# A change to a kernel

A Trainium2 kernel in raw Bass. Each change is traced through the code before it is run; then its result is given, and at the end why.

## The inputs

From the reference program:

~~~python
kernel_name = 'mk_gnn_preln_d4_gnn_r32_1f10a5'
~~~

The reference program's inputs, by name, type and shape:

~~~text
x: float32 [3125, 32]
src: int32 [53125]
dst: int32 [53125]
edge_attr_16: float32 [53125, 16]
edge_type_20: int32 [53125]
L0_gnn_V1: float32 [8, 32, 32]
L0_gnn_a1: float32 [20, 8]
L0_gnn_loop1: float32 [32, 32]
L0_gnn_b1: float32 [32]
L0_gnn_V2: float32 [8, 32, 32]
L0_gnn_a2: float32 [20, 8]
L0_gnn_loop2: float32 [32, 32]
L0_gnn_b2: float32 [32]
L2_gnn_W1f: float32 [80, 64]
L2_gnn_b1f: float32 [64]
L2_gnn_W2f: float32 [64, 32]
L2_gnn_b2f: float32 [32]
L2_gnn_W1b: float32 [80, 64]
L2_gnn_b1b: float32 [64]
L2_gnn_W2b: float32 [64, 32]
L2_gnn_b2b: float32 [32]
L2_gnn_W1n: float32 [64, 64]
L2_gnn_b1n: float32 [64]
L2_gnn_W2n: float32 [64, 32]
L2_gnn_b2n: float32 [32]
L3_gnn_Wq: float32 [32, 32]
L3_gnn_Wk: float32 [32, 32]
L3_gnn_Wv: float32 [32, 32]
L3_gnn_Wo: float32 [32, 32]
~~~

## The kernel

This version passes the check below. Parts that the changes do not touch are left out, as marked.

~~~python
from contextlib import ExitStack
import concourse.bass as bass
from concourse import mybir
ALU = mybir.AluOpType
ACT = mybir.ActivationFunctionType
F32 = mybir.dt.float32
BF16 = mybir.dt.bfloat16
F16 = mybir.dt.float16
I32 = mybir.dt.int32
U32 = mybir.dt.uint32
AX_X = mybir.AxisListType.X
P = 128
N = 3125
E = 53125
R = 20
NBASIS = 8
F = 32
FE = 16
HID = 64
HEADS, DH = 4, 8
LN_EPS = 1e-5
NB = (N + P - 1) // P
NP_ = NB * P
LAST = N - (NB - 1) * P
# ... lines 25 to 32 stand in the diff
assert EC % (SG * SB) == 0
QJ = (NB // 4) * P + LAST
NEG = -1.0e30
OW = F + HEADS
BANK = 512
class Steps:
    def __init__(self, eng, sem, base=0):
        self.eng, self.sem, self.base, self.count = eng, sem, base, 0
    def done(self, instruction):
# ... lines 42 to 47 stand in the diff
        return stack.enter_context(nc.sbuf_tensor(name, shape, dt))
    def ps(stack, name, shape, dt=F32):
        return stack.enter_context(nc.psum_tensor(name, shape, dt))
    taken = []
    def sem(stack, name):
        taken.append(stack.enter_context(nc.semaphore(name)))
        return taken[-1]
# ... lines 55 to 65 left out
    with ctx:
        d = {
            "sorted": nc.dram_tensor("sorted_edges", (T * P, REC), F32, kind="Internal").ap(),
            "messages": nc.dram_tensor("message_table", (NP_ * R, F), F32, kind="Internal").ap(),
            "nodes": nc.dram_tensor("node_table", (NP_, F), F32, kind="Internal").ap(),
            "kv": nc.dram_tensor("kv_table", (NP_, 2 * F), F32, kind="Internal").ap(),
# ... lines 72 to 99 left out
def sort_edges(nc, a, s, d, sb, ps, sem):
    with ExitStack() as st:
        stage = sb(st, "stage", [EP, EC, REC])
# ... lines 103 to 107 left out
        with ExitStack() as st2:
# ... lines 109 to 137 left out
            with nc.Block() as block:
# ... lines 139 to 175 left out
                def _(dve):
# ... lines 177 to 202 left out
                    dve.tensor_tensor(off[:], off[:], run[:, 0:NB], ALU.subtract).then_inc(cols, 1)
# ... lines 204 to 237 left out
        with ExitStack() as st2:
            sbuf = [sb(st2, f"scatter_rows{g}", [EP, SG, REC]) for g in range(SB)]
            ibuf = [sb(st2, f"scatter_index{g}", [EP, SG], U32) for g in range(SB)]
# ... lines 241 to 245 left out
            with nc.Block() as block:
# ... lines 247 to 262 left out
                def _(act):
                    def copies(i, first):
                        for g in range(SB):
                            if not first:
                                act.wait_ge(sent[g], i * (16 * SG))
                            act.copy(sbuf[g][:], stage[:, bass.ds((i * SB + g) * SG, SG), :]).then_inc(rows_ready, 1)
# ... lines 269 to 273 left out
                def _(dve):
                    def copies(i, first):
                        for g in range(SB):
                            if not first:
                                dve.wait_ge(sent[g], i * (16 * SG))
                            dve.tensor_copy(ibuf[g][:], row[:, bass.ds((i * SB + g) * SG, SG)]).then_inc(index_ready, 1)
# ... lines 280 to 289 left out
    with ExitStack() as st:
        f = sb(st, "index_scratch", [P, T])
        back = sem(st, "records_back")
        vs = sem(st, "index_steps")
# ... lines 294 to 305 left out
def norm_vector(dve, s, v, ln_var, ln_std):
# ... lines 307 to 314 left out
    dve.tensor_scalar(stat[:, 1, :], stat[:, 0, :], 1.0 / F, LN_EPS, ALU.mult, ALU.add).then_inc(ln_var, 1)
    dve.wait_ge(ln_std, 1)
    v.done(dve.reciprocal(stat[:, 3, :], stat[:, 2, :]))
    v.done(dve.scalar_tensor_tensor(out=h3, in0=c3, scalar=0.0, in1=bc(3), op0=ALU.max, op1=ALU.mult))
# ... lines 319 to 321 left out
def transpose_nodes(pe, s, pt, h_ready, turned, taken):
    pe.wait_ge(h_ready, 1)
    for c in range((NB + 3) // 4):
# ... lines 325 to 329 left out
        last.then_inc(turned, 1)
def copy_transposed(eng, copy, s, pt, turned, taken):
    for c in range((NB + 3) // 4):
        n = min(4 * P, NP_ - 4 * P * c)
        eng.wait_ge(turned, c + 1)
        copy(s["hT"][0:F, 4 * P * c:4 * P * c + n], pt[c % 2][0:F, 0:n]).then_inc(taken, 1)
TURNS = (NB + 3) // 4
def table_stage(nc, a, s, d, sb, ps, sem, st, layer):
# ... lines 338 to 344 left out
    py = [[ps(st, f"p_message{layer}{i}{j}", [P, BANK]) for j in range(2)] for i in range(2)]
    x_in, x_zeroed, w_in, wstep, w_ready = (sem(st, f"{n}{layer}") for n in ("x_in", "x_zeroed", "w_in", "wsteps", "w_ready"))
    h_ready, vs, ln_var, ln_std = (sem(st, f"{n}{layer}") for n in ("h_ready", "vsteps", "ln_var", "ln_std"))
    turned, taken, made = (sem(st, f"{n}{layer}") for n in ("turned", "taken", "messages_made"))
    got = [sem(st, f"message_copied{layer}{j}") for j in range(2)]
    out = [sem(st, f"message_out{layer}{i}") for i in range(2)]
    def sp_part(sp):
        sp.dma_start(V[:], a[f"L0_gnn_V{layer}"].rearrange("b i o -> i b o")).then_inc(w_in, 16)
        sp.dma_start(coef[:], a[f"L0_gnn_a{layer}"].rearrange("(z r) b -> z (r b)", z=1)
                     .to_broadcast([F, R * NBASIS])).then_inc(w_in, 16)
# ... lines 355 to 364 left out
    def pool_part(pool):
# ... lines 366 to 375 left out
        pool.sem_inc(w_ready, 1)
    def dve_part(dve):
# ... lines 378 to 383 left out
        dve.sem_inc(h_ready, 1)
# ... lines 385 to 390 left out
    def act_part(act):
        if layer == 1:
            norm_scalar(act, s, ln_var, ln_std)
        for b in range(NB):
# ... lines 395 to 397 left out
            act.copy(y[b % 2][:, half:2 * half], py[b % 2][1][:, 0:half]).then_inc(got[1], 1)
# ... lines 399 to 406 left out
                    pe.wait_ge(got[j], b - 1)
            for j in range(2):
                last = pe.matmul(py[b % 2][j][:, 0:half], s["hT"][0:F, b * P:(b + 1) * P],
                                 w2[:, j * half:(j + 1) * half], start=True, stop=True)
            last.then_inc(made, 1)
# ... lines 412 to 430 stand in the diff
                                out=rows[b][:, t, :], out_offset=None, in_=table,
                                in_offset=bass.IndirectOffsetOnAxis(ap=ibuf[b][:, t:t + 1], axis=0))\
# ... lines 433 to 441 stand in the diff
                            last = dve.tensor_scalar(hot[b][:, t, :], s["iota"][:],
                                                     s["rec"][:, bass.ds(g * G + t, 1), DSTL], None, ALU.is_equal)
# ... lines 444 to 458 stand in the diff
                                             start=False, stop=True, skip_group_check=True)
                        last.then_inc(used, 1)
            if "sp" in parts:
                @block.sync
                def _(sp):
# ... lines 464 to 468 left out
def relational_layers(nc, a, s, d, sb, ps, sem):
    def layer(k, after):
        with ExitStack() as st0:
# ... lines 472 to 484 left out
            add_up_pass(nc, s, sb, ps, sem, f"rel{k}", d["messages"], s["idx_msg"], init, after)
# ... lines 486 to 502 left out
def residual_norm(nc, s, d, sb, ps, sem, tag, acc):
    with ExitStack() as st:
        vs, ln_var, ln_std, h_ready, h_out = (sem(st, f"{n}_{tag}") for n in
                                              ("res_steps", "ln_var", "ln_std", "h_ready", "h_out"))
        with nc.Block() as block:
            @block.vector
            def _(dve):
# ... lines 510 to 512 left out
                dve.sem_inc(h_ready, 1)
# ... lines 514 to 522 left out
def sum_layer(nc, a, s, d, sb, ps, sem):
    with ExitStack() as st0:
        zeros = sb(st0, "sum_zeros", [1, BANK])
        zeroed = sem(st0, "sum_zeroed")
        def init(st, acc):
            def pe_part(pe):
                pe.wait_ge(zeroed, 1)
# ... lines 530 to 533 left out
        with nc.Block() as block:
            @block.vector
            def _(dve):
                dve.memset(zeros[:], 0.0).then_inc(zeroed, 1)
# ... lines 538 to 541 left out
def flow_layer(nc, a, s, d, sb, ps, sem):
    XW = 2 * F + FE + 1
    with ExitStack() as st:
        W1 = sb(st, "flow_w1", [XW, 2 * HID])
        W2 = sb(st, "flow_w2", [2 * HID, 2 * F])
        b2 = sb(st, "flow_b2", [P, 2 * F])
# ... lines 548 to 555 left out
        w_in, w_zero = sem(st, "flow_weights_in"), sem(st, "flow_w2_zeroed")
        with ExitStack() as st2:
            iotaj = sb(st2, "iota_j", [P, QJ], F16)
            srcj = sb(st2, "source_j", [P, T])
            qm = sb(st2, "source_q_mask", [P, T, 4], BF16)
# ... lines 561 to 588 stand in the diff
                    w1f, w1b = a["L2_gnn_W1f"], a["L2_gnn_W1b"]
                    for rows, frm, bwd in ((0, F, 0), (F, 0, F)):
                        sp.dma_start(W1[rows:rows + F, 0:HID], w1f[frm:frm + F, :]).then_inc(w_in, 16)
                        sp.dma_start(W1[rows:rows + F, HID:2 * HID], w1b[bwd:bwd + F, :]).then_inc(w_in, 16)
                    sp.dma_start(W1[2 * F:2 * F + FE, 0:HID], w1f[2 * F:2 * F + FE, :]).then_inc(w_in, 16)
                    sp.dma_start(W1[2 * F:2 * F + FE, HID:2 * HID], w1b[2 * F:2 * F + FE, :]).then_inc(w_in, 16)
                    sp.dma_start(W1[XW - 1:XW, 0:HID], to_row(a["L2_gnn_b1f"], HID)).then_inc(w_in, 16)
                    sp.dma_start(W1[XW - 1:XW, HID:2 * HID], to_row(a["L2_gnn_b1b"], HID)).then_inc(w_in, 16)
                    sp.dma_start(b2[:, 0:F], to_row(a["L2_gnn_b2f"], F).to_broadcast([P, F])).then_inc(w_in, 16)
                    sp.dma_start(b2[:, F:2 * F], to_row(a["L2_gnn_b2b"], F).to_broadcast([P, F])).then_inc(w_in, 16)
# ... lines 599 to 603 left out
                    sp.dma_start(W2[0:HID, 0:F], a["L2_gnn_W2f"]).then_inc(w_in, 16)
                    sp.dma_start(W2[HID:2 * HID, F:2 * F], a["L2_gnn_W2b"]).then_inc(w_in, 16)
# ... lines 606 to 611 left out
                def _(dve):
                    v = Steps(dve, vs)
                    dve.memset(W2[:], 0.0).then_inc(w_zero, 1)
# ... lines 615 to 623 left out
                    v.done(dve.tensor_scalar(si2[:], si2[:], 3, None, ALU.bitwise_and))
                    v.done(dve.tensor_copy(sf[:], si2[:]))
                    for q in range(4):
                        dve.scalar_tensor_tensor(out=qm[:, :, q], in0=sf[:], scalar=float(q), in1=s["rec"][:, :, ONE],
                                                 op0=ALU.is_equal, op1=ALU.mult)
# ... lines 629 to 669 stand in the diff
                        v.done(dve.tensor_tensor(rest[b][:], mb, parts[b][:, :, 0, :], ALU.subtract))
                        v.done(dve.tensor_copy(parts[b][:, :, 1, :], rest[b][:]))
                        assert v.count == MS
                        dve.tensor_tensor(parts[b][:, :, 2, :], rest[b][:], parts[b][:, :, 1, :], ALU.subtract)\
                            .then_inc(msg_ready, 1)
                        dve.wait_ge(msg_ready, g + 1)
                        for k in range(3):
                            last = dve.tensor_tensor(
                                S[b][:, :, k, :].rearrange("p t (q f) -> p t q f", q=4),
# ... lines 679 to 784 stand in the diff
            px = [ps(st2, f"p_node{i}", [P, BANK]) for i in range(2)]
            po = ps(st2, "p_node_out", [P, 2 * BANK])
            vs, b_ready, b_turned, b_taken, t_turned, t_taken, h_done, h_ready, o_done, ln_var, ln_std, x_ready, h_out = (
                sem(st2, f"node_{n}") for n in ("steps", "back_ready", "back_turned", "back_taken", "turned", "taken",
                                                "hidden_done", "hidden_ready", "out_done", "ln_var", "ln_std",
                                                "x_ready", "h_out"))
            with nc.Block() as block:
                @block.vector
                def _(dve):
                    v = Steps(dve, vs)
                    dve.tensor_copy(back[:], accB[:, 0:QJ]).then_inc(b_ready, 1)
# ... lines 796 to 802 left out
                    for c in range(TURNS):
                        n = min(4, NB - 4 * c) * P
                        dve.wait_ge(t_turned, c + 1)
                        if c >= 2:
                            dve.wait_ge(h_done, c - 1)
                        dve.tensor_copy(FT[c % 2][:, 0:n], px[c % 2][0:2 * F, 0:n]).then_inc(t_taken, 1)
                    dve.wait_ge(o_done, 1)
# ... lines 810 to 813 left out
                def _(act):
                    for c in range(TURNS):
                        n = min(4, NB - 4 * c) * P
                        act.wait_ge(h_done, c + 1)
# ... lines 818 to 824 left out
                def _(pe):
# ... lines 826 to 840 left out
                    for c in range(TURNS):
# ... lines 842 to 847 left out
                        pe.matmul(po[0:HID, (c % 2) * BANK:(c % 2) * BANK + n], Wn1[:], FT[c % 2][:, 0:n],
                                  start=True, stop=True).then_inc(h_done, 1)
# ... lines 850 to 854 left out
                    last.then_inc(o_done, 1)
def attention_layer(nc, a, s, d, out, sb, ps, sem):
    with ExitStack() as st:
        q = sb(st, "att_q", [P, NB * F])
        Wo = sb(st, "att_wo", [F, F])
        tmax = sb(st, "tile_max", [P, T, HEADS])
        O = sb(st, "tile_sums", [P, T, OW])
        w_in = sem(st, "att_weights_in")
        with ExitStack() as st2:
# ... lines 864 to 867 left out
            turned, taken, q_done, q_taken, kv_out, kv_taken, h_ready, w_sent = (
                sem(st2, f"att_{n}") for n in
                ("turned", "taken", "qkv_done", "q_taken", "kv_out", "kv_taken", "h_ready", "w_sent"))
            with nc.Block() as block:
# ... lines 872 to 881 left out
                def _(dve):
                    dve.sem_inc(h_ready, 1)
# ... lines 884 to 894 left out
                def _(pe):
# ... lines 896 to 898 left out
                    for c in range(TURNS):
                        if c >= 2:
                            pe.wait_ge(q_taken, c - 1)
                            pe.wait_ge(kv_taken, c - 1)
                        for b in range(4 * c, min(4 * c + 4, NB)):
                            last = pe.matmul(pp[c % 2][:, 3 * F * (b % 4):3 * F * (b % 4 + 1)],
# ... lines 905 to 924 stand in the diff
            pP = ps(st2, "p_att_parts", [P, 2 * BANK], BF16)
            pR = [ps(st2, f"p_att_scores{t}", [P, BANK]) for t in range(G)]
            pO = ps(st2, "p_att_sums", [P, BANK])
            (indexed, hot_ready, go, ot_done, ot_copied, q_done, vs, parts_ready, parts_turned, parts_copied,
             score_done, max_ready, rows_done, gap_ready, e_ready, msg_ready, o_done, o_copied, pre, max_kept, go_pe) = (
                sem(st2, f"attp_{n}") for n in
# ... lines 931 to 937 stand in the diff
                    pool.memset(pick[:], 0.0).then_inc(pre, 1)
                    pool.wait_ge(pre, 1)
                    n = 1
                    for k in range(3):
                        for t in range(G):
                            v = pick[:, t * HEADS:(t + 1) * HEADS, :]
                            pool.affine_select(out=v, in_=v, compare_op=ALU.not_equal, fill=1.0,
                                               base=-((t * 3 + k) * HEADS), pattern=[[-1, HEADS], [0, P]],
                                               channel_multiplier=1).then_inc(pre, 1)
# ... lines 947 to 960 stand in the diff
                                    out=KV[b][:, t, :], out_offset=None, in_=d["kv"],
                                    in_offset=bass.IndirectOffsetOnAxis(ap=ibuf[b][:, t:t + 1], axis=0))\
# ... lines 963 to 978 stand in the diff
                        v.done(dve.tensor_reduce(sc[b][:].rearrange("p t h -> p (t h)"),
                                                 prod[:].rearrange("p t (h e) -> p (t h) e", e=DH), AX_X, ALU.add))
# ... lines 981 to 1041 stand in the diff
                            c = pe.snap(regs[t], min_val=0, max_val=(NB - 1) * F)
# ... lines 1043 to 1054 stand in the diff
                            pe.matmul(r, s["identb"][:], away[b][:, t, :].unsqueeze(1).to_broadcast([P, HEADS, P]),
                                      start=True, stop=False, skip_group_check=True)
                            for h in range(HEADS):
# ... lines 1058 to 1083 stand in the diff
            dblk = sb(st2, "tile_blocks", [1, T + 1])
            edge = sb(st2, "block_edges", [1, 2 * T])
            m1 = sb(st2, "max_so_far", [P, HEADS, T])
            m2 = sb(st2, "max_of_block", [P, HEADS, T])
            w = sb(st2, "tile_weight", [P, T, HEADS])
# ... lines 1089 to 1095 left out
            vs, e_ready, rep, gap, wexp, weighed, summed, att_ready, turned, taken, o_done, x_ready, x_out = (
                sem(st2, f"join_{n}") for n in ("steps", "edges_ready", "replicated", "gap_ready", "exp_ready",
# ... lines 1098 to 1101 left out
            with nc.Block() as block:
                @block.vector
                def _(dve):
# ... lines 1105 to 1111 left out
                    dve.tensor_copy(edge[:, T:2 * T - 1], edge[:, 1:T]).then_inc(e_ready, 1)
# ... lines 1113 to 1123 left out
                    dve.tensor_tensor(w[:], tmax[:], m2[:].rearrange("p h t -> p t h"), ALU.subtract).then_inc(gap, 1)
                    dve.wait_ge(wexp, 1)
                    for lo in range(0, T, T // 2):
# ... lines 1127 to 1129 left out
                        dve.tensor_tensor(O[:, sl, F:OW], O[:, sl, F:OW], w[:, sl], ALU.mult).then_inc(weighed, 1)
# ... lines 1131 to 1138 left out
                    for c in range(TURNS):
                        n = min(4, NB - 4 * c) * P
                        dve.wait_ge(turned, c + 1)
                        dve.tensor_copy(aT[:, 4 * P * c:4 * P * c + n], pe_[c % 2][0:F, 0:n]).then_inc(taken, 1)
                    dve.wait_ge(o_done, 1)
                    dve.tensor_tensor(s["x"][:], po[:, 0:NB * F], s["x"][:], ALU.add).then_inc(x_ready, 1)
                @block.scalar
                def _(act):
                    act.wait_ge(gap, 1)
                    act.activation(w[:], w[:], ACT.Exp).then_inc(wexp, 1)
                @block.tensor
                def _(pe):
# ... lines 1151 to 1155 left out
                    regs = [pe.alloc_register(f"join_col{t}") for t in range(G)]
# ... lines 1157 to 1168 left out
                    for c in range(TURNS):
# ... lines 1170 to 1174 left out
                        last.then_inc(turned, 1)
# ... lines 1176 to 1179 left out
                    last.then_inc(o_done, 1)
# ... lines 1181 to 1205 left out
~~~

## The check

Each version is built for the chip and then run in the instruction-level simulator with its race detector on. The run must end, and the outputs must be finite and agree with the reference within bounds. A version can fail by a data race, a semaphore race, a deadlock, NaN or inf, wrong values, a read of memory that it has not written, or a refusal by the build. The simulator fills memory that was never written with NaN and refuses most reads of bytes that still belong to an earlier tile.

## Change 1, to the kernel above

~~~diff
--- before.py
+++ after.py
@@ -25,8 +25,10 @@
 EP, EC = 125, 425
 assert EP * EC == E
 G = 4
-T = ((E - NB) // P + NB + 2 * G - 1) // (2 * G) * (2 * G)
+BUFS = 4
+T = ((E - NB) // P + NB + BUFS * G - 1) // (BUFS * G) * (BUFS * G)
 NG = T // G
+ROUNDS = NG // BUFS
 ONE, DSTL, SRC, TYPE, REC = FE, FE + 1, FE + 2, FE + 3, FE + 4
 SG = 5
 SB = 5
@@ -42,6 +44,18 @@
         instruction.then_inc(self.sem, 1)
         self.count += 1
         self.eng.wait_ge(self.sem, self.base + self.count)
+def pipeline(eng, step, lag):
+    for k in range(BUFS):
+        step(0, k)
+    with eng.Fori(1, ROUNDS) as i:
+        for k in range(BUFS):
+            step(i, k)
+    for k in range(lag):
+        step(ROUNDS, k)
+def stage(function, i, k, behind, *more):
+    i, k = i + (k - behind) // BUFS, (k - behind) % BUFS
+    if not isinstance(i, int) or 0 <= i < ROUNDS:
+        function(i, i * BUFS + k, k, *more)
 def build(nc, a, out):
     ctx = ExitStack()
     def sb(stack, name, shape, dt=F32):
@@ -412,19 +426,19 @@
     return {"sp": sp_part, "pool": pool_part, "dve": dve_part, "act": act_part, "pe": pe_part}
 def add_up_pass(nc, s, sb, ps, sem, name, table, index, init, finish):
     with ExitStack() as st:
-        rows = [sb(st, f"{name}_rows{b}", [P, G, F]) for b in range(2)]
-        ibuf = [sb(st, f"{name}_index{b}", [P, G], U32) for b in range(2)]
-        hot = [sb(st, f"{name}_onehot{b}", [P, G, P]) for b in range(2)]
+        rows = [sb(st, f"{name}_rows{b}", [P, G, F]) for b in range(BUFS)]
+        ibuf = [sb(st, f"{name}_index{b}", [P, G], U32) for b in range(BUFS)]
+        hot = [sb(st, f"{name}_onehot{b}", [P, G, P]) for b in range(BUFS)]
         acc = ps(st, f"{name}_acc", [P, 2 * BANK])
-        gathered = [sem(st, f"{name}_gathered{b}") for b in range(2)]
+        gathered = [sem(st, f"{name}_gathered{b}") for b in range(BUFS)]
         indexed, hot_ready, used, go = (sem(st, f"{name}_{n}") for n in ("indexed", "onehot_ready", "used", "waits"))
         parts = init(st, acc)
         with nc.Block() as block:
             @block.gpsimd
             def _(pool):
-                with pool.Fori(0, NG // 2) as it:
-                    for b in range(2):
-                        pool.wait_ge(indexed, it * 2 + b + 1)
+                with pool.Fori(0, ROUNDS) as i:
+                    for b in range(BUFS):
+                        pool.wait_ge(indexed, i * BUFS + b + 1)
                         pool.sem_inc(go, 1)
                         for t in range(G):
                             pool.indirect_dma_start(
@@ -433,9 +447,9 @@
                                 .then_inc(gathered[b], 16)
             @block.vector
             def _(dve):
-                with dve.Fori(0, NG // 2) as it:
-                    for b in range(2):
-                        g = it * 2 + b
+                with dve.Fori(0, ROUNDS) as i:
+                    for b in range(BUFS):
+                        g = i * BUFS + b
                         dve.wait_ge(used, g + 1)
                         dve.tensor_copy(ibuf[b][:], index[:, bass.ds(g * G, G)]).then_inc(indexed, 1)
                         for t in range(G):
@@ -444,15 +458,15 @@
                         last.then_inc(hot_ready, 1)
             @block.tensor
             def _(pe):
-                pe.sem_inc(used, 2)
+                pe.sem_inc(used, BUFS)
                 parts["pe"](pe)
                 regs = [pe.alloc_register(f"{name}_col{t}") for t in range(G)]
-                with pe.Fori(0, NG // 2) as it:
-                    for b in range(2):
-                        g = it * 2 + b
+                with pe.Fori(0, ROUNDS) as i:
+                    for b in range(BUFS):
+                        g = i * BUFS + b
                         pe.load(regs, s["dcol"][0:1, 0, bass.ds(g * G, G)])
                         pe.wait_ge(hot_ready, g + 1)
-                        pe.wait_ge(gathered[b], it * (16 * G) + 16 * G)
+                        pe.wait_ge(gathered[b], i * (16 * G) + 16 * G)
                         for t in range(G):
                             col = pe.snap(regs[t], min_val=0, max_val=(NB - 1) * F)
                             last = pe.matmul(acc[:, bass.ds(col, F)], hot[b][:, t, :], rows[b][:, t, :],
@@ -561,28 +575,28 @@
             si = sb(st2, "source_int", [P, T], I32)
             si2 = sb(st2, "source_int2", [P, T], I32)
             sf = sb(st2, "source_q", [P, T])
-            ibuf = [sb(st2, f"flow_index{b}", [P, G], U32) for b in range(2)]
-            hot = [sb(st2, f"flow_onehot{b}", [P, G, P]) for b in range(2)]
-            X = [sb(st2, f"flow_x{b}", [P, G, XW]) for b in range(2)]
+            ibuf = [sb(st2, f"flow_index{b}", [P, G], U32) for b in range(BUFS)]
+            hot = [sb(st2, f"flow_onehot{b}", [P, G, P]) for b in range(BUFS)]
+            X = [sb(st2, f"flow_x{b}", [P, G, XW]) for b in range(BUFS)]
             OT = sb(st2, "flow_onehot_turned", [P, G, P])
             XT = sb(st2, "flow_x_turned", [XW, G * P])
             H = sb(st2, "flow_hidden", [2 * HID, G * P])
-            M = [sb(st2, f"flow_messages{b}", [P, G, 2 * F]) for b in range(2)]
-            rest = [sb(st2, f"flow_rest{b}", [P, G, F]) for b in range(2)]
-            parts = [sb(st2, f"flow_parts{b}", [P, G, 3, F], BF16) for b in range(2)]
-            S = [sb(st2, f"flow_by_q{b}", [P, G, 3, 4 * F], BF16) for b in range(2)]
-            J = [sb(st2, f"flow_onehot_j{b}", [P, G, QJ], BF16) for b in range(2)]
+            M = [sb(st2, f"flow_messages{b}", [P, G, 2 * F]) for b in range(BUFS)]
+            rest = [sb(st2, f"flow_rest{b}", [P, G, F]) for b in range(BUFS)]
+            parts = [sb(st2, f"flow_parts{b}", [P, G, 3, F], BF16) for b in range(BUFS)]
+            S = [sb(st2, f"flow_by_q{b}", [P, G, 3, 4 * F], BF16) for b in range(BUFS)]
+            J = [sb(st2, f"flow_onehot_j{b}", [P, G, QJ], BF16) for b in range(BUFS)]
             pOT = ps(st2, "p_onehot_turned", [P, BANK])
             pXT = ps(st2, "p_x_turned", [P, BANK])
             pH = ps(st2, "p_hidden", [P, BANK])
-            pQM = ps(st2, "p_dst_and_messages", [P, BANK])
+            pQ = ps(st2, "p_dst_rows", [P, BANK])
             (const, vs, indexed, hot_ready, used, go, ot_done, ot_copied, q_done, q_copied, ea_copied, xt_done,
-             xt_copied, h_done, hid_ready, m_done, ms, msg_ready, s_ready, pre, zeroed) = (
+             xt_copied, h_done, hid_ready, m_done, ms, msg_ready, s_ready, m_taken, j_ready) = (
                 sem(st2, f"flow_{n}") for n in
                 ("const", "steps", "indexed", "hot_ready", "used", "waits", "ot_done", "ot_copied", "q_done",
                  "q_copied", "ea_copied", "xt_done", "xt_copied", "h_done", "hid_ready", "m_done", "mstep",
-                 "msg_ready", "s_ready", "prepared", "zeroed"))
-            gathered = [sem(st2, f"flow_gathered{b}") for b in range(2)]
+                 "msg_ready", "s_ready", "m_taken", "j_ready"))
+            gathered = [sem(st2, f"flow_gathered{b}") for b in range(BUFS)]
             with nc.Block() as block:
                 @block.sync
                 def _(sp):
@@ -629,41 +643,40 @@
             with nc.Block() as block:
                 @block.gpsimd
                 def _(pool):
-                    with pool.Fori(0, NG // 2) as it:
-                        for b in range(2):
-                            pool.wait_ge(indexed, it * 2 + b + 1)
+                    with pool.Fori(0, ROUNDS) as i:
+                        for b in range(BUFS):
+                            pool.wait_ge(indexed, i * BUFS + b + 1)
                             pool.sem_inc(go, 1)
                             for t in range(G):
                                 pool.indirect_dma_start(
                                     out=X[b][:, t, 0:F], out_offset=None, in_=d["nodes"],
                                     in_offset=bass.IndirectOffsetOnAxis(ap=ibuf[b][:, t:t + 1], axis=0))\
                                     .then_inc(gathered[b], 16)
-                def gathered_count(g, b):
-                    return g * (8 * G) + (16 * G - b * 8 * G)
                 @block.vector
                 def _(dve):
-                    MS = 5
-                    def indices_and_onehots(g, b):
+                    MS = 4
+                    def indices_and_onehots(i, g, b):
                         dve.wait_ge(used, g + 1)
                         dve.tensor_copy(ibuf[b][:], s["idx_src"][:, bass.ds(g * G, G)]).then_inc(indexed, 1)
                         for t in range(G):
                             last = dve.tensor_scalar(hot[b][:, t, :], s["iota"][:],
                                                      s["rec"][:, bass.ds(g * G + t, 1), DSTL], None, ALU.is_equal)
                         last.then_inc(hot_ready, 1)
-                    def source_onehots(g, b):
-                        for t in range(G):
-                            dve.tensor_scalar(J[b][:, t, :], iotaj[:], srcj[:, bass.ds(g * G + t, 1)], None,
-                                              ALU.is_equal)
-                    def destination_rows(g, b):
+                    def source_onehots(i, g, b):
+                        for t in range(G):
+                            last = dve.tensor_scalar(J[b][:, t, :], iotaj[:], srcj[:, bass.ds(g * G + t, 1)], None,
+                                                     ALU.is_equal)
+                        last.then_inc(j_ready, 1)
+                    def destination_rows(i, g, b):
                         dve.wait_ge(q_done, g + 1)
-                        dve.tensor_copy(X[b][:, :, F:2 * F], pQM[:, 0:G * F].rearrange("p (t f) -> p t f", f=F))\
+                        dve.tensor_copy(X[b][:, :, F:2 * F], pQ[:, 0:G * F].rearrange("p (t f) -> p t f", f=F))\
                             .then_inc(q_copied, 1)
-                    def messages(g, b):
+                    def messages(i, g, b):
                         v = Steps(dve, ms, g * MS)
                         dve.wait_ge(m_done, g + 1)
-                        v.done(dve.tensor_tensor(
-                            M[b][:], pQM[:, G * F:3 * G * F].rearrange("p (t f) -> p t f", f=2 * F),
-                            b2[:].unsqueeze(1).to_broadcast([P, G, 2 * F]), ALU.add))
+                        dve.tensor_tensor(M[b][:], pH[:, 0:2 * G * F].rearrange("p (t f) -> p t f", f=2 * F),
+                                          b2[:].unsqueeze(1).to_broadcast([P, G, 2 * F]), ALU.add).then_inc(m_taken, 1)
+                        dve.wait_ge(m_taken, g + 2)
                         v.done(dve.tensor_scalar(M[b][:], M[b][:], 0.0, None, ALU.max))
                         mb = M[b][:, :, F:2 * F]
                         v.done(dve.tensor_copy(parts[b][:, :, 0, :], mb))
@@ -679,106 +692,91 @@
                                 parts[b][:, :, k, :].unsqueeze(2).to_broadcast([P, G, 4, F]),
                                 qm[:, bass.ds(g * G, G), :].unsqueeze(3).to_broadcast([P, G, 4, F]), ALU.mult)
                         last.then_inc(s_ready, 1)
-                    def head():
-                        indices_and_onehots(0, 0)
-                        indices_and_onehots(1, 1)
-                        source_onehots(0, 0)
-                        destination_rows(0, 0)
-                        messages(0, 0)
-                    def step(g, b):
-                        source_onehots(g + 1, 1 - b)
-                        destination_rows(g + 1, 1 - b)
-                        messages(g + 1, 1 - b)
-                        indices_and_onehots(g + 2, b)
-                    head()
-                    with dve.Fori(0, (NG - 2) // 2) as it:
-                        for k in range(2):
-                            step(it * 2 + k, k)
-                    source_onehots(NG - 1, 1)
-                    destination_rows(NG - 1, 1)
-                    messages(NG - 1, 1)
+                    def step(i, k):
+                        stage(messages, i, k, 2)
+                        stage(destination_rows, i, k, 1)
+                        stage(indices_and_onehots, i, k, 0)
+                        stage(source_onehots, i, k, 2)
+                    pipeline(dve, step, 2)
                 @block.scalar
                 def _(act):
-                    def group(g, b):
+                    def edges(i, g, b):
                         act.wait_ge(xt_done, g + 1)
                         act.copy(X[b][:, :, 2 * F:XW], s["rec"][:, bass.ds(g * G, G), 0:FE + 1]).then_inc(ea_copied, 1)
+                    def turned(i, g, b):
                         act.wait_ge(ot_done, g + 1)
                         act.copy(OT[:].rearrange("p t e -> p (t e)"), pOT[:]).then_inc(ot_copied, 1)
-                        act.wait_ge(xt_done, g + 3)
+                        act.wait_ge(xt_done, g + 1 + BUFS)
                         act.copy(XT[:], pXT[0:XW, :]).then_inc(xt_copied, 1)
                         act.wait_ge(h_done, g + 1)
                         act.activation(H[:], pH[:], ACT.Relu).then_inc(hid_ready, 1)
-                    with act.Fori(0, NG // 2) as it:
-                        for b in range(2):
-                            group(it * 2 + b, b)
+                    def step(i, k):
+                        stage(edges, i, k, 0)
+                        stage(turned, i, k, 0)
+                    pipeline(act, step, 0)
                 @block.tensor
                 def _(pe):
-                    regs = [[pe.alloc_register(f"flow_col{b}{t}") for t in range(G)] for b in range(2)]
+                    regs = [[pe.alloc_register(f"flow_col{b}{t}") for t in range(G)] for b in range(BUFS)]
                     def col(b, t):
                         return pe.snap(regs[b][t], min_val=0, max_val=(NB - 1) * F)
-                    def turn_onehots(g, b):
+                    def turn_onehots(i, g, b):
                         pe.wait_ge(hot_ready, g + 1)
                         for t in range(G):
                             last = pe.transpose(pOT[:, t * P:(t + 1) * P], hot[b][:, t, :], s["ident"][:])
                         last.then_inc(ot_done, 1)
-                    def pick_destinations(g, b):
+                    def pick_destinations(i, g, b):
                         pe.load(regs[b], s["dcol"][0:1, 0, bass.ds(g * G, G)])
                         pe.wait_ge(ot_copied, g + 1)
                         for t in range(G):
-                            last = pe.matmul(pQM[:, t * F:(t + 1) * F], OT[:, t, :], s["h"][:, bass.ds(col(b, t), F)],
+                            last = pe.matmul(pQ[:, t * F:(t + 1) * F], OT[:, t, :], s["h"][:, bass.ds(col(b, t), F)],
                                              start=True, stop=True)
                         last.then_inc(q_done, 1)
-                    def turn_inputs(g, b):
-                        pe.wait_ge(gathered[b], gathered_count(g, b))
+                    def turn_inputs(i, g, b):
+                        pe.wait_ge(gathered[b], i * (16 * G) + 16 * G)
                         pe.wait_ge(q_copied, g + 1)
                         pe.wait_ge(ea_copied, g + 1)
                         for t in range(G):
                             last = pe.transpose(pXT[0:XW, t * P:(t + 1) * P], X[b][:, t, :], s["ident"][:])
                         last.then_inc(xt_done, 1)
-                    def first_products(g, b):
+                    def first_products(i, g, b):
                         pe.wait_ge(xt_copied, g + 1)
+                        pe.wait_ge(m_taken, g + 1)
                         pe.matmul(pH[:], W1[:], XT[:], start=True, stop=True).then_inc(h_done, 1)
-                    def second_products(g, b):
+                    def second_products(i, g, b):
                         pe.wait_ge(hid_ready, g + 1)
                         for t in range(G):
-                            last = pe.matmul(pQM[:, (G + 2 * t) * F:(G + 2 * t + 2) * F], H[:, t * P:(t + 1) * P],
-                                             W2[:], start=True, stop=True)
+                            last = pe.matmul(pH[:, 2 * t * F:2 * (t + 1) * F], H[:, t * P:(t + 1) * P], W2[:],
+                                             start=True, stop=True)
                         last.then_inc(m_done, 1)
-                    def add_up(g, b, t):
+                    def add_up(i, g, b, t):
                         if t == 0:
                             pe.wait_ge(msg_ready, g + 1)
                         pe.matmul(accF[:, bass.ds(col(b, t), F)], hot[b][:, t, :], M[b][:, t, 0:F],
                                   start=False, stop=True, skip_group_check=True)
                         if t == 0:
                             pe.wait_ge(s_ready, g + 1)
+                            pe.wait_ge(j_ready, g + 1)
                         for k in range(3):
                             for lo, hi in ((0, BANK), (BANK, QJ)):
                                 last = pe.matmul(accB[:, lo:hi], S[b][:, t, k, :],
                                                  J[b][:, t, lo:hi], start=False, stop=True, skip_group_check=True)
                         if t == G - 1:
                             last.then_inc(used, 1)
-                    pe.sem_inc(used, 2)
-                    pe.sem_inc(xt_done, 2)
+                    pe.sem_inc(used, BUFS)
+                    pe.sem_inc(xt_done, BUFS)
+                    pe.sem_inc(m_taken, 1)
                     clear_acc(pe, s, zeros, [x[:, i * BANK:(i + 1) * BANK] for x in (accF, accB) for i in range(2)])
-                    for stage in (turn_onehots, pick_destinations, turn_inputs, first_products, second_products):
-                        stage(0, 0)
-                    def step(g, b):
-                        n, c = g + 1, 1 - b
-                        turn_onehots(n, c)
-                        add_up(g, b, 0)
-                        pick_destinations(n, c)
-                        add_up(g, b, 1)
-                        turn_inputs(n, c)
-                        add_up(g, b, 2)
-                        first_products(n, c)
-                        add_up(g, b, 3)
-                        second_products(n, c)
-                    with pe.Fori(0, (NG - 2) // 2) as it:
-                        for k in range(2):
-                            step(it * 2 + k, k)
-                    step(NG - 2, 0)
-                    for t in range(G):
-                        add_up(NG - 1, 1, t)
+                    def step(i, k):
+                        stage(turn_onehots, i, k, 0)
+                        stage(add_up, i, k, 2, 0)
+                        stage(pick_destinations, i, k, 0)
+                        stage(add_up, i, k, 2, 1)
+                        stage(turn_inputs, i, k, 0)
+                        stage(add_up, i, k, 2, 2)
+                        stage(first_products, i, k, 0)
+                        stage(add_up, i, k, 2, 3)
+                        stage(second_products, i, k, 0)
+                    pipeline(pe, step, 2)
         with ExitStack() as st2:
             FT = [sb(st2, f"flow_total_turned{i}", [2 * F, 4 * P]) for i in range(2)]
             HT = sb(st2, "node_hidden", [HID + 1, TURNS * 4 * P])
@@ -905,20 +903,20 @@
                                              s["hT"][0:F, b * P:(b + 1) * P], Wp[:], start=True, stop=True)
                         last.then_inc(q_done, 1)
         with ExitStack() as st2:
-            ibuf = [sb(st2, f"att_index{b}", [P, G], U32) for b in range(2)]
-            hot = [sb(st2, f"att_onehot{b}", [P, G, P]) for b in range(2)]
-            KV = [sb(st2, f"att_kv_rows{b}", [P, G, 2 * F]) for b in range(2)]
-            OT = [sb(st2, f"att_onehot_turned{b}", [P, G, P]) for b in range(2)]
-            away = [sb(st2, f"att_mask{b}", [P, G, P], BF16) for b in range(2)]
+            ibuf = [sb(st2, f"att_index{b}", [P, G], U32) for b in range(BUFS)]
+            hot = [sb(st2, f"att_onehot{b}", [P, G, P]) for b in range(BUFS)]
+            KV = [sb(st2, f"att_kv_rows{b}", [P, G, 2 * F]) for b in range(BUFS)]
+            OT = [sb(st2, f"att_onehot_turned{b}", [P, G, P]) for b in range(BUFS)]
+            away = [sb(st2, f"att_mask{b}", [P, G, P], BF16) for b in range(BUFS)]
             prod = sb(st2, "att_products", [P, G, F])
-            sc = [sb(st2, f"att_scores{b}", [P, G, HEADS]) for b in range(2)]
+            sc = [sb(st2, f"att_scores{b}", [P, G, HEADS]) for b in range(BUFS)]
             rest = sb(st2, "att_scores_rest", [P, G, HEADS])
             part = sb(st2, "att_score_parts", [P, G, 3, HEADS], BF16)
-            partT = [sb(st2, f"att_parts_turned{b}", [3 * G * HEADS, P], BF16) for b in range(2)]
+            partT = [sb(st2, f"att_parts_turned{b}", [3 * G * HEADS, P], BF16) for b in range(BUFS)]
             pick = sb(st2, "att_pick", [3 * G * HEADS, G * HEADS, P], BF16)
             gap = sb(st2, "att_gap", [P, G, HEADS])
-            msg = [sb(st2, f"att_messages{b}", [P, G, OW]) for b in range(2)]
-            tm = [sb(st2, f"att_tile_max{b}", [P, G, HEADS]) for b in range(2)]
+            msg = [sb(st2, f"att_messages{b}", [P, G, OW]) for b in range(BUFS)]
+            tm = [sb(st2, f"att_tile_max{b}", [P, G, HEADS]) for b in range(BUFS)]
             negb = sb(st2, "att_mask_bias", [P, 1])
             pOT = ps(st2, "p_att_onehot", [P, BANK])
             pQ = ps(st2, "p_att_rows", [P, BANK])
@@ -931,7 +929,7 @@
                 ("indexed", "hot_ready", "waits", "ot_done", "ot_copied", "q_done", "steps", "parts_ready",
                  "parts_turned", "parts_copied", "score_done", "max_ready", "rows_done", "gap_ready", "e_ready",
                  "msg_ready", "o_done", "o_copied", "prepared", "max_kept", "tensor_waits"))
-            gathered = [sem(st2, f"att_gathered{b}") for b in range(2)]
+            gathered = [sem(st2, f"att_gathered{b}") for b in range(BUFS)]
             with nc.Block() as block:
                 @block.gpsimd
                 def _(pool):
@@ -947,14 +945,12 @@
                             n += 1
                             pool.wait_ge(pre, n)
                     pool.memset(negb[:], NEG)
-            def gathered_count(g, b):
-                return g * (8 * G) + (16 * G - b * 8 * G)
             with nc.Block() as block:
                 @block.gpsimd
                 def _(pool):
-                    with pool.Fori(0, NG // 2) as it:
-                        for b in range(2):
-                            pool.wait_ge(indexed, it * 2 + b + 1)
+                    with pool.Fori(0, ROUNDS) as i:
+                        for b in range(BUFS):
+                            pool.wait_ge(indexed, i * BUFS + b + 1)
                             pool.sem_inc(go, 1)
                             for t in range(G):
                                 pool.indirect_dma_start(
@@ -963,16 +959,17 @@
                                     .then_inc(gathered[b], 16)
                 @block.vector
                 def _(dve):
-                    VS = 6
-                    def indices_and_onehots(g, b):
+                    VS = 5
+                    def indices_and_onehots(i, g, b):
                         dve.wait_ge(o_done, g + 1)
                         dve.tensor_copy(ibuf[b][:], s["idx_src"][:, bass.ds(g * G, G)]).then_inc(indexed, 1)
                         for t in range(G):
                             last = dve.tensor_scalar(hot[b][:, t, :], s["iota"][:],
                                                      s["rec"][:, bass.ds(g * G + t, 1), DSTL], None, ALU.is_equal)
                         last.then_inc(hot_ready, 1)
-                    def scores(g, b, v):
-                        dve.wait_ge(gathered[b], gathered_count(g, b))
+                    def scores(i, g, b):
+                        v = Steps(dve, vs, g * VS)
+                        dve.wait_ge(gathered[b], i * (16 * G) + 16 * G)
                         dve.wait_ge(q_done, g + 1)
                         v.done(dve.tensor_tensor(prod[:], pQ[:, 0:G * F].rearrange("p (t f) -> p t f", f=F),
                                                  KV[b][:, :, 0:F], ALU.mult))
@@ -981,61 +978,71 @@
                         v.done(dve.tensor_copy(part[:, :, 0, :], sc[b][:]))
                         v.done(dve.tensor_tensor(rest[:], sc[b][:], part[:, :, 0, :], ALU.subtract))
                         v.done(dve.tensor_copy(part[:, :, 1, :], rest[:]))
+                        assert v.count == VS
                         dve.tensor_tensor(part[:, :, 2, :], rest[:], part[:, :, 1, :], ALU.subtract)\
                             .then_inc(parts_ready, 1)
-                    def maxima(g, b, v):
+                    def maxima(i, g, b):
+                        dve.wait_ge(max_kept, g + 1)
                         for t in range(G):
                             dve.wait_ge(score_done, g * G + t + 1)
                             last = dve.tensor_reduce(tm[b][:, t, :], pR[t][:].rearrange("p (h e) -> p h e", h=HEADS),
                                                      AX_X, ALU.max)
                         last.then_inc(max_ready, 1)
-                    def messages(g, b, v):
+                    def gaps(i, g, b):
                         dve.wait_ge(rows_done, g + 1)
-                        dve.tensor_tensor(gap[:], sc[b][:], pQ[:, G * F:G * (F + HEADS)]
-                                          .rearrange("p (t h) -> p t h", h=HEADS), ALU.subtract).then_inc(gap_ready, 1)
+                        dve.tensor_tensor(gap[:], sc[b][:], pO[:, 0:G * HEADS].rearrange("p (t h) -> p t h", h=HEADS),
+                                          ALU.subtract).then_inc(gap_ready, 1)
+                    def messages(i, g, b):
                         dve.wait_ge(e_ready, g + 1)
                         dve.tensor_tensor(msg[b][:, :, 0:F].rearrange("p t (h e) -> p t h e", e=DH),
                                           KV[b][:, :, F:2 * F].rearrange("p t (h e) -> p t h e", e=DH),
                                           msg[b][:, :, F:OW].unsqueeze(3).to_broadcast([P, G, HEADS, DH]), ALU.mult)\
                             .then_inc(msg_ready, 1)
-                    def group(g, b):
-                        v = Steps(dve, vs, g * 5)
-                        indices_and_onehots(g, b)
-                        scores(g, b, v)
-                        maxima(g, b, v)
-                        messages(g, b, v)
-                    with dve.Fori(0, NG // 2) as it:
-                        for b in range(2):
-                            group(it * 2 + b, b)
+                    def step(i, k):
+                        stage(maxima, i, k, 3)
+                        stage(scores, i, k, 2)
+                        stage(gaps, i, k, 3)
+                        stage(indices_and_onehots, i, k, 0)
+                        stage(messages, i, k, 3)
+                    pipeline(dve, step, 3)
                 @block.scalar
                 def _(act):
-                    def group(g, b):
+                    def masks(i, g, b):
                         act.wait_ge(ot_done, g + 1)
                         flat = lambda x: x[:].rearrange("p t e -> p (t e)")
                         act.copy(flat(OT[b]), pOT[:]).then_inc(ot_copied, 1)
                         act.activation(flat(away[b]), pOT[:], ACT.Identity, scale=-NEG, bias=negb[:, 0:1])\
                             .then_inc(ot_copied, 1)
+                    def parts(i, g, b):
                         act.wait_ge(parts_turned, g + 1)
                         act.copy(partT[b][:], pP[0:3 * G * HEADS, 0:P]).then_inc(parts_copied, 1)
-                        act.wait_ge(max_ready, g + 1)
-                        act.copy(tmax[:, bass.ds(g * G, G), :], tm[b][:])
+                    def exponentials(i, g, b):
                         act.wait_ge(gap_ready, g + 1)
                         act.activation(msg[b][:, :, F:OW], gap[:], ACT.Exp).then_inc(e_ready, 1)
-                        act.wait_ge(o_done, g + 3)
+                    def keep_maxima(i, g, b):
+                        act.wait_ge(max_ready, g + 1)
+                        act.copy(tmax[:, bass.ds(g * G, G), :], tm[b][:]).then_inc(max_kept, 1)
+                    def keep_sums(i, g, b):
+                        act.wait_ge(o_done, g + 1 + BUFS)
                         act.copy(O[:, bass.ds(g * G, G), :].rearrange("p t w -> p (t w)"), pO[:, 0:G * OW])\
                             .then_inc(o_copied, 1)
-                    with act.Fori(0, NG // 2) as it:
-                        for b in range(2):
-                            group(it * 2 + b, b)
+                    act.sem_inc(max_kept, BUFS)
+                    def step(i, k):
+                        stage(parts, i, k, 1)
+                        stage(exponentials, i, k, 2)
+                        stage(masks, i, k, 0)
+                        stage(keep_maxima, i, k, 2)
+                        stage(keep_sums, i, k, 2)
+                    pipeline(act, step, 2)
                 @block.tensor
                 def _(pe):
                     regs = [pe.alloc_register(f"att_col{t}") for t in range(G)]
-                    def turn_onehots(g, b):
+                    def turn_onehots(i, g, b):
                         pe.wait_ge(hot_ready, g + 1)
                         for t in range(G):
                             last = pe.transpose(pOT[:, t * P:(t + 1) * P], hot[b][:, t, :], s["ident"][:])
                         last.then_inc(ot_done, 1)
-                    def pick_q(g, b):
+                    def pick_q(i, g, b):
                         pe.load(regs, s["dcol"][0:1, 0, bass.ds(g * G, G)])
                         pe.wait_ge(ot_copied, g * 2 + 2)
                         for t in range(G):
@@ -1043,12 +1050,12 @@
                             last = pe.matmul(pQ[:, t * F:(t + 1) * F], OT[b][:, t, :], q[:, bass.ds(c, F)],
                                              start=True, stop=True)
                         last.then_inc(q_done, 1)
-                    def turn_parts(g, b):
+                    def turn_parts(i, g, b):
                         pe.wait_ge(parts_ready, g + 1)
                         pe.sem_inc(go_pe, 1)
                         pe.transpose(pP[0:3 * G * HEADS, 0:P], part[:].rearrange("p t k h -> p (t k h)"),
                                      s["identb"][:]).then_inc(parts_turned, 1)
-                    def masked_scores(g, b):
+                    def masked_scores(i, g, b):
                         pe.wait_ge(parts_copied, g + 1)
                         for t in range(G):
                             r = pR[t][:].rearrange("p (h e) -> p h e", h=HEADS)
@@ -1058,26 +1065,29 @@
                                 last = pe.matmul(r[:, h, :], pick[:, t * HEADS + h, :], partT[b][:],
                                                  start=False, stop=True, skip_group_check=True)
                             last.then_inc(score_done, 1)
-                    def pick_maxima(g, b):
+                    def pick_maxima(i, g, b):
                         pe.wait_ge(max_ready, g + 1)
-                        for t in range(G):
-                            last = pe.matmul(pQ[:, G * F + t * HEADS:G * F + (t + 1) * HEADS], OT[b][:, t, :],
+                        pe.wait_ge(o_copied, g + 1)
+                        for t in range(G):
+                            last = pe.matmul(pO[:, t * HEADS:(t + 1) * HEADS], OT[b][:, t, :],
                                              tm[b][:, t, :], start=True, stop=True)
                         last.then_inc(rows_done, 1)
-                    def add_up(g, b):
+                    def add_up(i, g, b):
                         pe.wait_ge(msg_ready, g + 1)
-                        pe.wait_ge(o_copied, g + 1)
                         for t in range(G):
                             last = pe.matmul(pO[:, t * OW:(t + 1) * OW], hot[b][:, t, :], msg[b][:, t, :],
                                              start=True, stop=True)
                         last.then_inc(o_done, 1)
-                    pe.sem_inc(o_done, 2)
+                    pe.sem_inc(o_done, BUFS)
                     pe.sem_inc(o_copied, 1)
-                    with pe.Fori(0, NG // 2) as it:
-                        for b in range(2):
-                            g = it * 2 + b
-                            for stage in (turn_onehots, pick_q, turn_parts, masked_scores, pick_maxima, add_up):
-                                stage(g, b)
+                    def step(i, k):
+                        stage(masked_scores, i, k, 2)
+                        stage(pick_q, i, k, 1)
+                        stage(pick_maxima, i, k, 2)
+                        stage(turn_parts, i, k, 1)
+                        stage(turn_onehots, i, k, 0)
+                        stage(add_up, i, k, 2)
+                    pipeline(pe, step, 2)
         with ExitStack() as st2:
             begin = sb(st2, "block_begins", [P, T])
             end = sb(st2, "block_ends", [P, T])
~~~

### Trace

1. The hunks in order.
 - Constants: `BUFS = 4`, new `T`, `ROUNDS`.
 - Helpers: `pipeline` and `stage`.
 - `add_up_pass`: `rows`, `ibuf`, `hot`, `gathered` go to 4; `used` is seeded with `BUFS`.
 - Flow buffers go to 4; `pQM` becomes `pQ`; `pre, zeroed` become `m_taken, j_ready`.
 - Flow pool, DVE, ACT and PE: new stage order, messages move to `pH`, `MS = 4`, 16 registers.
 - Attention buffers go to 4; the maxima rows move from `pQ` to `pO`; `max_kept` is used; `VS = 5`; new orders with lags 3, 2, 2.

2. Sizes. NB = 25, (53125-25)//128 = 414, and 414+25 = 439. The old T was 446//8*8 = 440; the new one is 454//16*16 = 448, NG = 112, ROUNDS = 28. 28*4 = 112 groups, none lost. `[.., T]` rows stay below 512 fp32, and T//2 = 224 splits evenly. DRAM and SBUF shapes derive from T.

3. Space. QJ = 6*128+53 = 821, so J takes 4*821*2 = 6568 bytes, four of them 26272. With hot 8192, X 5184, M 4096, rest 2048, parts 3072, S 12288, the flow rings take about 61 KB, roughly 30 KB growth. `rec` is 35840 bytes. Attention's `O` is 448*36*4 = 64512, its ring growth about 17 KB. Printed items stay far under 208 KiB. PSUM in flow: accF 2, accB 2, pOT, pXT, pH, pQ = 8 banks. Attention: pOT, pQ, pP (2048 bytes), pR 4, pO = 8.

4. `stage` arithmetic. At i=0, k=0, behind 2: -2//4 = -1, skipped. At k=2 it gives i=0, slot 0. At i=5, k=1, behind 3: i=4, slot 2, g=18; true g is 21-3 = 18. Tail: lag 2 at i=28 gives g=110 and 111; behind 1 gives 111 and then i=28, skipped. DVE lag 3 with behind 3 gives 109, 110, 111. Every stage runs 112 times. The name `stage` in `sort_edges` is local there, and the PE loops that shadowed it are gone.

5. `add_up_pass`. `used` starts at 4; DVE for g waits g+1, so g=4 needs 5, which is group 0 added up. Before that the PE waited `gathered[b] >= i*64+64`, four DMAs of 16. The slot's `ibuf`, `rows` and `hot` are thus free. One semaphore per slot means later gathers cannot fill an earlier count.

6. Flow, PE against DVE. Could `first_products(g)` overwrite messages in `pH`? It waits `m_taken >= g+1`: seed 1 plus the reads of messages 0..g-1, each attached to the reading add. DVE itself waits g+2 before changing M, and message 0 can only run after `m_done`, hence after the seed. `second_products` overwrites hidden values only after `hid_ready`. Closed by those waits.

7. Flow, remaining memory. `pQ`: `pick_destinations(g+1)` follows `turn_inputs(g)`, which waited `q_copied >= g+1`. `pOT`: the next turn follows `ot_copied`. `OT` and `XT`: ACT waited `xt_done >= g+5` and `h_done` in the previous group. `H`: `h_done(g)` comes after `second_products(g-1)`, since matmuls complete in program order, as the Trainium skill's TensorE page states. J for g-2 is written after `indices(g)` waited for add-up g-4, so its old reader g-6 is done; `j_ready` covers the read. M, S, hot, ibuf and the columns of X that the gathers and DVE write are held by `used >= g+1`; the columns of X that ACT's `edges` writes are held by its wait `xt_done >= g+1`.

8. `MS`: done-wrapped operations are max, copy, subtract, copy = 4; the fifth became `m_taken`. Bases are 0, 4, ..., 444 and the assert agrees. PE registers for g-2 lie in another slot's four, so loading slot g does not disturb them. `pre` and `zeroed` might be named in omitted flow lines; no printed flow line names them.

9. Flow deadlock. PE step g waits for DVE `indices(g)`, messages(g-2) and J(g-2), all in DVE step g. These need `used` from PE step g-2, `m_done` from g-2 and `q_done` from g-1. PE `turn_inputs(g)` needs `destination_rows(g)`, DVE step g+1, preceded only by messages(g-1), ready since PE step g-1. No cycle. Tail g=111 is served by DVE steps (28,0) and (28,1).

10. Attention, `pO` sharing. `pick_maxima(g)` writes columns 0..15 after `o_copied >= g+1`, seed 1 plus sums 0..g-1 copied. DVE reads after `rows_done`. `add_up(g)` overwrites 0..143 after `msg_ready`, which follows `e_ready`, which follows `gap_ready` on that very read. In PE step order no other write to `pO` falls between. The removed `o_copied` wait in `add_up` is subsumed by the one in `pick_maxima`.

11. Attention single buffers. `part`: scores(g) waits `q_done(g)`, issued after `turn_parts(g-1)`. `pQ`: `pick_q(g)` follows `turn_parts(g-1)`, which waited `parts_ready`. `gap`: messages(g-1) waited `e_ready` before gaps(g). `pP`: masked_scores(g-1) waited `parts_copied` just before `turn_parts(g)`. `pR`: the rewrite follows pick_maxima of the previous group, which waited `max_ready`. `pOT`: `pick_q(g-1)` waited 2g, both ACT reads. `tm[b]`: `max_kept >= g+1` with seed 4 means copy g-4 done, and `score_done(g)` follows PE's read. `OT`, `away`, `partT`, `msg`, `KV` have readers at g-4 that precede the chained waits. `VS`: prod, reduce, copy, subtract, copy = 5.

12. Attention deadlock, g=10. PE step 9 runs masked 7, pick_q 8, pick_maxima 7, turn_parts 8. Maxima 7 is first in DVE step 10, which needs DVE step 9 finished: messages 6 needs exponentials 6 in ACT step 8, after parts 7, turned in PE step 8 from scores 7 in DVE step 9. Scores 7 precedes gaps 6 and messages 6, so the chain resolves. `o_copied >= 8` needs sums 6, from PE step 8 whose message is DVE step 9's last item. Indices 9 needs `o_done >= 10`, add-up 5 in PE step 7. All earlier; no cycle.

13. Weighing. Operands remain legal: transposes and matmuls write PSUM, DVE reads at most one PSUM tensor. The unseen risks are PE register pressure (16 held, more snapped columns), on which the Trainium skill does not say, and omitted uses of the dropped names. The riskiest new access is `pick_maxima` into `pO`, closed by `pe.wait_ge(o_copied, g + 1)`. The printed lines forecast a pass.

Verdict before the run: it passes the check (chance of passing: 82 in 100).

### Result

The version passed the check.

## Why change 1 passed

A near version failed with a data race:

~~~text
RaceCondition: Single-core race (core 0)
READ(flow_messages0) without proper synchronization with prior op WRITE(flow_messages0) which is DVE instruction #1968, but this READ is only synchronized with DVE instructions through #1962.
Prior Instruction I-3179 : DVE TensorTensor wait:S[flow_m_done]>=1 out=[dt.float32@flow_messages0_set:[[256, 128], [1, 256]]] in=[dt.float32@p_hidden_set:[[512, 128], [1, 256]], dt.float32@flow_b2_set:[[64, 128], [0, 4], [1, 64]]] op=AluOpType.add  update:S[flow_m_taken]++1
[cut]
~~~

From that version to this one:

~~~diff
--- before.py
+++ after.py
@@ -677,5 +677,5 @@
                         dve.tensor_tensor(M[b][:], pH[:, 0:2 * G * F].rearrange("p (t f) -> p t f", f=2 * F),
                                           b2[:].unsqueeze(1).to_broadcast([P, G, 2 * F]), ALU.add).then_inc(m_taken, 1)
-                        dve.wait_ge(m_taken, g + 1)
+                        dve.wait_ge(m_taken, g + 2)
                         v.done(dve.tensor_scalar(M[b][:], M[b][:], 0.0, None, ALU.max))
                         mb = M[b][:, :, F:2 * F]
~~~

The easiest place to break is the first write of `M[b]`. The bias add now updates `m_taken`, which tells the PE that `pH` is free, and the same semaphore must also hold DVE until its own write has completed.

`pe.sem_inc(m_taken, 1)` puts the count one ahead. After the add of group g it stands at g + 2, so `dve.wait_ge(m_taken, g + 2)` is met only when that add has completed. `first_products` needs only groups 0 to g - 1 read, so its `g + 1` is right.

The near version used `g + 1` on DVE too. At group 0 it waits for 1, which the seed alone supplies. The in-place max on `M[b]` can then read while the add is still writing. The message shows exactly this: a READ of `flow_messages0` against instruction #1968, the `TensorTensor` add that reads `p_hidden` and updates `flow_m_taken`, with DVE synchronized only through #1962. The reader is likely the max.

The deciding rule is from the Trainium skill's VectorE page, and the message agrees: queue order and the DRAIN do not make a same-engine read-after-write safe. The seed and the counts are in the code.

The trace in hindsight. The forecast was right. Step 6 decided it: it counted the seed and tied `g+2` to the add before M is changed.

Step 3 is false in "its ring growth about 17 KB". One more attention slot takes 7120 bytes per partition, so two add 14240 bytes. The conclusion on space is unaffected.

Steps 8 and 13 left open whether omitted lines use `pre` or `zeroed`, and whether the registers suffice. Step 3 totalled only printed items. The passing build and run settle all three for this version, but nothing about a run on a chip.

To carry over. When a step's completion increment moves to a semaphore that another engine seeds, recount both waits: the producer's own read-after-write wait must exceed the seed plus all earlier increments, while the other engine's wait may be one lower if it needs only the earlier steps done, as `first_products` does.
